# A change to a kernel

A Trainium2 kernel in raw Bass. Each change is traced through the code before it is run; then its result is given, and at the end why.

## The inputs

From the reference program:

~~~python
kernel_name = 'mk_flamingo_gated_d1_seqx_r2_c4f081'
~~~

The reference program's inputs, by name, type and shape:

~~~text
x: float32 [8, 100, 1024]
ctx_512: float32 [8, 722, 256]
g_xattn: float32 [1]
g_ffn: float32 [1]
L0_xattn_Wq: float32 [1024, 1024]
L0_xattn_Wkv_expand: float32 [2048, 256]
L0_xattn_Wout: float32 [1024, 1024]
L0_ffn_w1: float32 [4096, 1024]
L0_ffn_w2: float32 [1024, 4096]
~~~

## The kernel

This version passes the check below. Parts that the changes do not touch are left out, as marked.

~~~python
from contextlib import ExitStack
import concourse.bass as bass
from concourse import mybir
# ... lines 4 to 10 stand in the diff
P = 128
B, S, H = 8, 100, 1024
L = 256
HD = 64
F = 4096
N = B * S
HALF = N // 2
HB = B // 2
KC = H // P
LC = L // P
FC = F // P
LN_EPS = 1e-5
# ... lines 23 to 54 stand in the diff
        k_T = region_h[:, 2 * N:4 * N].rearrange("p (r t) -> p r t", r=2)
        v_rows = region_h[0:S, 4 * N:4 * N + 2 * B * P].rearrange("p (r b f) -> p r b f", r=2, b=B)
        xc_rows = region_h[0:S, 0:HB * H].rearrange("p (b f) -> p b f", b=HB)
        xi_rows = region_h[0:S, HB * H:HB * H + H].bitcast(I16).rearrange("p (r f) -> p r f", r=2)
# ... lines 59 to 61 left out
        NSM = 3
# ... lines 63 to 66 left out
        region_c = sb("region_c", [P, LC * N], F32)
        ctx_sb = region_c[:].rearrange("p (c t) -> p c t", c=LC)
# ... lines 69 to 78 left out
        diag = sb("diag", [S, 2, HALF], F32)
        ident = sb("ident", [P, P], F32)
        ident_b = sb("ident_b", [P, P], BF16)
        ones = sb("ones", [P, P], F32)
# ... lines 83 to 88 stand in the diff
        srcp = sb("srcp", [S, 2, HB], F32)
        gates = sb("gates", [P, 2], F32)
# ... lines 91 to 130 stand in the diff
            p, i = divmod(n, NTILE)
            return (0, 12, 22, 34)[p] + i // (PER, PER, PER, 2)[p]
        tiles_of = {}
# ... lines 134 to 136 left out
        LAST_SLOT = slot_of(NT - 1)
# ... lines 138 to 154 left out
                        10: [("root", 1)], 12: [("round", 4)], 13: [("round", 5)], 14: [("xq", 4)],
                        15: [("round", 6)], 16: [("xq", 5)], 17: [("round", 7)], 18: [("xq", 6)], 19: [("xq", 7)],
                        20: [("d", 1)]}
# ... lines 158 to 180 stand in the diff
                    sp.dma_start(stage[:, n % NSTAGE, :], (w1, w2)[p // 2][i]).then_inc(stage_in[n % NSTAGE], 16)
            for half in range(2):
                for o in range(KC):
                    u = KC * half + o
                    sp.wait_ge(y_added, u + 1)
                    sp.dma_start(out_t[o, :, half * HALF:(half + 1) * HALF], y_sb[:, u % 2, :])\
                        .then_inc(y_out[u % 2], 16)
            for r in range(2):
                sp.wait_ge(y_out[r], 16 * KC)
        @block.gpsimd
        def _(pool):
            pool.memset(ident[:], 0.0).then_inc(pool_own, 1)
            pool.memset(ident_b[:], 0.0).then_inc(pool_own, 1)
            pool.memset(mask[:], 0.0).then_inc(pool_own, 1)
            pool.memset(ones[:], 1.0).then_inc(consts_made, 1)
            pool.wait_ge(pool_own, 3)
            for m in (ident, ident_b):
                pool.affine_select(out=m[:], in_=m[:], compare_op=ALU.not_equal, fill=1.0, base=0,
                                   pattern=[[-1, P]], channel_multiplier=1).then_inc(consts_made, 1)
            pool.affine_select(out=mask[:], in_=mask[:], compare_op=ALU.is_ge, fill=NEG, base=0,
                               pattern=[[-1, S]], channel_multiplier=1).then_inc(consts_made, 1)
            def round_tile(n):
# ... lines 203 to 206 left out
                    pool.wait_ge(scale_done, p // 2 + 1)
                if t >= NWI:
# ... lines 209 to 214 stand in the diff
                    pool.wait_ge(max_done, s + 1)
                    nc.gpsimd.tensor_tensor(sm[:, r], sm[:, r], smax[:, s % 2, :].to_broadcast([S, HB, S]),
                                            ALU.subtract).then_inc(shifted, 1)
                tiles = [n for n in tiles_of.get(s, []) if n // NTILE % 2 == 1]
                for n in tiles[0:1]:
                    round_tile(n)
                if s < NGROUP:
# ... lines 222 to 227 stand in the diff
                pool.wait_ge(s_out, half + 1)
                for j in range(FC):
# ... lines 230 to 232 left out
                    nc.gpsimd.tensor_tensor(h, h, s_bc, ALU.mult).then_inc(h_mul, 1)
        @block.scalar
# ... lines 235 to 258 stand in the diff
                w = stage[:, n % NSTAGE, :]
# ... lines 260 to 272 stand in the diff
                    act.wait_ge(p_turned, g + 1)
                    if g >= 2:
                        act.wait_ge(pv_done, g - 1)
                    nc.scalar.copy(pT[:, g % 2, :], bank[5 + g % 2][0:S, 0:HALF]).then_inc(pT_out, 1)
# ... lines 277 to 289 stand in the diff
                        abs_tile(n)
            def centre(n):
                act.wait_ge(mean_done, n + 1)
                if n == 0:
                    act.wait_ge(pv_done, NGROUP)
                if n == HB:
                    act.wait_ge(xi_done, HB)
                for t in range(2):
                    ins = nc.scalar.activation(xc_rows[:, n % HB, t * 512:(t + 1) * 512],
                                               bank[3 + 2 * (n % 2) + t][0:S, :], ACT.Identity,
                                               bias=tiny[:, 7, n:n + 1])
                ins.then_inc(xc_done, 1)
            def ln2_root(half):
                act.wait_ge(ln2_var, half + 1)
                hs = slice(half * HB, (half + 1) * HB)
                root(tiny[:, 1, hs], tiny[:, 0, hs]).then_inc(ln2_sd, 1)
            def round_x(n):
# ... lines 307 to 309 left out
                nc.scalar.activation(xi_rows[:, n % 2, :], xc_rows[:, n % HB, :], ACT.Copy,
                                     scale=tiny[:, 5, n:n + 1]).then_inc(xi_done, 1)
            def copy_xq(n):
                act.wait_ge(xq_turned, n + 1)
                src = bank[7][:, 0:KC * S // 2].bitcast(BF16).rearrange("p (c t) -> p c t", c=KC)
                nc.scalar.copy(xq_T[:, :, n * S:(n + 1) * S], src).then_inc(xq_out, 1)
            def copy_d(half):
                act.wait_ge(d_done, half + 1)
                nc.scalar.copy(d_bc[:, half, :], bank[7][:, 0:HALF]).then_inc(d_out, 1)
            def gelu(half, j):
# ... lines 320 to 323 left out
                elif q == 0:
                    act.wait_ge(o_done, 2 * KC)
                nc.scalar.activation(h_ring[:, q % HSLOTS, :], bank[q % 3][:, 0:HALF], ACT.Gelu).then_inc(h_done, 1)
            def round_h(q):
# ... lines 328 to 332 left out
                nc.scalar.copy(hint[:, q % 2, :], h_ring[:, q % HSLOTS, :]).then_inc(h_int, 1)
            def copy_s(half):
# ... lines 335 to 340 left out
                nc.scalar.copy(e_bc[:, half, :], bank[4][:, 0:HALF]).then_inc(s_out, 1)
# ... lines 342 to 367 left out
        def _(dve):
            count = [0]
            def link(ins):
                count[0] += 1
                ins.then_inc(dve_own, 1)
                dve.wait_ge(dve_own, count[0])
            def masked_(ins):
                ins.then_inc(masked, 1)
                dve.wait_ge(masked, s + 1)
            def inv_root(hs):
                ve, sd, r, t = (tiny[:, i, hs] for i in range(4))
                link(nc.vector.reciprocal(r, sd))
                link(nc.vector.tensor_tensor(t, r, r, ALU.mult))
# ... lines 381 to 407 stand in the diff
                nc.vector.tensor_copy(v_rows[:, c % 2, half * HB:(half + 1) * HB, :],
                                      bank[u % 3][0:S, :].rearrange("p (b f) -> p b f", b=HB)).then_inc(v_out, 1)
            def clip_tile(n):
                p, i = divmod(n, NTILE)
                t = p // 2 * NTILE + i
                dve.wait_ge(w_int, t + 1)
                if t == 0:
                    dve.wait_ge(tr1_done, 2 * KC)
                if t == NTILE:
                    dve.wait_ge(proj_done, UNITS * KC)
                wq = (w1_q, w2_q)[p // 2]
                dst = wq[:, i] if p < 2 else wq[:, i // 4, i % 4 * KC:(i % 4 + 1) * KC]
                nc.vector.tensor_scalar(dst, wint[:, t % NWI, :].rearrange("p (k m) -> p k m", k=KC), 1.0, -1.0,
                                        ALU.min, ALU.max, saturate=False).then_inc(w_quant, 1)
            def sum_columns(w):
                dve.wait_ge(abs_done, NTILE * (w + 1))
                nc.vector.tensor_reduce(wtot[:, w, 0:1], wsum[:, w, :], AX.X, ALU.add).then_inc(sums_done, 1)
            def finish_scale(w):
                dve.wait_ge(tot_done, w + 1)
                link(nc.vector.tensor_scalar(wtot[:, w, 1:2], bank[7][:, 0:1], 1.0 / (F * H), Q_EPS,
                                             ALU.mult, ALU.max))
# ... lines 429 to 443 stand in the diff
                    dve.wait_ge(consts_made, 4)
                if s >= NSM:
                    dve.wait_ge(p_turned, s - NSM + 1)
                masked_(nc.vector.tensor_tensor(sm[:, r], bank[3 + s % 2][0:S, 0:HALF].rearrange("p (b k) -> p b k", b=HB),
                                             mask[:].unsqueeze(1).to_broadcast([S, HB, S]), ALU.add))
# ... lines 449 to 454 stand in the diff
                if s in SUM_SLOT:
                    sum_columns(SUM_SLOT[s])
                dve.wait_ge(exp_done, s + 1)
                link(nc.vector.tensor_reduce(ssum[:, s % 2, :], sm[:, r], AX.X, ALU.add))
                if s >= 2:
                    dve.wait_ge(normed, s - 1)
                nc.vector.reciprocal(srcp[:, s % 2, :], ssum[:, s % 2, :]).then_inc(rcp_done, 1)
            def gated_add(u):
                half, o = divmod(u, KC)
# ... lines 464 to 472 stand in the diff
                for t in range(2):
                    last = nc.vector.bn_stats(bn[:, n, t, :], bank[3 + 2 * (n % 2) + t][0:S, :])
                link(last)
                link(nc.vector.bn_aggr(mv[:, n, :], bn[:, n, :, :]))
                nc.vector.tensor_scalar(tiny[:, 7, n:n + 1], mv[:, n, 0:1], -1.0, None, ALU.mult).then_inc(mean_done, 1)
            def ln2_absmax(n):
                dve.wait_ge(xc_done, n + 1)
                link(nc.vector.tensor_reduce(tiny[:, 4, n:n + 1], xc_rows[:, n % HB, :], AX.X, ALU.max,
                                             apply_absolute_value=True))
            def ln2_var_step(half):
                hs = slice(half * HB, (half + 1) * HB)
                nc.vector.tensor_scalar(tiny[:, 0, hs], mv[:, hs, 1], LN_EPS, None, ALU.add).then_inc(ln2_var, 1)
            def ln2_scales(half):
                hs = slice(half * HB, (half + 1) * HB)
# ... lines 487 to 492 left out
                nc.vector.scalar_tensor_tensor(k, t, Q_MAX, r, ALU.mult, ALU.mult).then_inc(k_done, 1)
# ... lines 494 to 497 left out
            def spread(r, v):
                return nc.vector.tensor_tensor(diag[:, r, :].rearrange("p (b k) -> p b k", b=HB),
                                               ident[0:S, 0:S].unsqueeze(1).to_broadcast([S, HB, S]),
                                               v.to_broadcast([S, HB, S]), ALU.mult)
            def cast_x(n):
                dve.wait_ge(xi_done, n + 1)
# ... lines 504 to 510 stand in the diff
                if u == 1:
                    finish_scale(1)
                if u >= 2:
                    for n in tiles_of[34 + u - 2]:
                        clip_tile(n)
                o = u - KC
                if 1 <= o <= 4:
                    ln2_stats(o - 1)
                if 2 <= o <= 5:
# ... lines 520 to 525 left out
                    cast_x(1)
                if o == 6:
                    cast_x(2)
                if o == 7:
                    cast_x(3)
            for s in (48, 49):
                for n in tiles_of[s]:
                    clip_tile(n)
            def scale_block(q):
                dve.wait_ge(f1_done, q + 1)
                if q % FC == 0:
# ... lines 537 to 539 left out
            def run_max(g):
# ... lines 541 to 543 left out
                if g % (FC // HG) == 0:
                    if g:
                        dve.wait_ge(run_turned, 1)
                    nc.vector.tensor_reduce(run, h, AX.X, ALU.max, apply_absolute_value=True).then_inc(run_done, 1)
# ... lines 548 to 551 left out
            def cast_h(q):
                dve.wait_ge(h_int, q + 1)
                half, j = divmod(q, FC)
                if q == 0:
                    dve.wait_ge(xq_turned, B)
# ... lines 557 to 588 left out
            for u in range(2 * KC):
# ... lines 590 to 601 left out
                dve.wait_ge(y_scaled, u + 1)
                nc.vector.tensor_tensor(y, y, x2_T[:, o, half * HALF:(half + 1) * HALF], ALU.add).then_inc(y_added, 1)
# ... lines 604 to 650 stand in the diff
                for b in range(HB):
                    t = slice((half * HB + b) * S, (half * HB + b + 1) * S)
                    last = nc.tensor.matmul(bank[3 + g % 2][0:S, b * S:(b + 1) * S], q_T[rows, c % 2, t],
                                            k_T[rows, c % 2, t], start=True, stop=True)
                last.then_inc(scores_done, 1)
            def turn_p(g):
# ... lines 657 to 659 left out
                for b in range(HB):
                    last = nc.tensor.transpose(bank[5 + g % 2][0:S, b * S:(b + 1) * S], sm[:, g % NSM, b, :],
                                               ident[0:S, 0:S])
                last.then_inc(p_turned, 1)
            def weigh_v(g):
                c, half, h = g // 4, g // 2 % 2, g % 2
# ... lines 666 to 672 stand in the diff
                    last = nc.tensor.matmul(bank[7][HD * h:HD * (h + 1), b * S:(b + 1) * S],
                                            v_rows[:, c % 2, half * HB + b, HD * h:HD * (h + 1)],
# ... lines 675 to 698 stand in the diff
                    pe.wait_ge((masked, pT_out)[n], NGROUP)
                else:
                    pe.wait_ge(xc_done, n - 1)
                for c in range(KC):
                    last = nc.tensor.transpose(bank[3 + 2 * (n % 2) + c // 4][0:S, c % 4 * P:(c % 4 + 1) * P],
                                               x2_T[:, c, n * S:(n + 1) * S], ident[:])
                last.then_inc(x2_turned, 1)
            def turn_xq(n):
# ... lines 707 to 714 left out
                for c in range(KC):
                    last = nc.tensor.transpose(out[:, c * S:(c + 1) * S], xb_rows[:, n % 2, c * P:(c + 1) * P],
                                               ident_b[0:S, 0:S])
                last.then_inc(xq_turned, 1)
# ... lines 719 to 723 left out
            def hidden(q):
                half, j = divmod(q, FC)
                if q < 3:
                    pe.wait_ge(x2_out, 2 * KC)
# ... lines 728 to 733 left out
                for k in range(KC):
                    last = nc.tensor.matmul(bank[q % 3][:, 0:HALF], w1_q[:, j, k, :],
                                            xq_T[:, k, half * HALF:(half + 1) * HALF],
                                            start=(k == 0), stop=(k == KC - 1))
                last.then_inc(f1_done, 1)
            def turn_run(half):
                pe.wait_ge(run_done, FC // HG * (half + 1))
                for b in range(HB):
                    last = nc.tensor.transpose(bank[3][0:S, b * P:(b + 1) * P], run[:, b * S:(b + 1) * S], ident[:])
                last.then_inc(run_turned, 1)
# ... lines 744 to 748 left out
            def output(u):
# ... lines 750 to 759 left out
                for k in range(FC):
                    last = nc.tensor.matmul(bank[q % 3][:, 0:HALF], w2_q[:, o, k, :], hq[half][:, k, :],
                                            start=(k == 0), stop=(k == FC - 1))
# ... lines 763 to 786 stand in the diff
                    turn_x2(o)
                if o in (6, 7):
# ... lines 789 to 803 left out
def kernel(x, ctx_512, g_xattn, g_ffn, L0_xattn_Wq, L0_xattn_Wkv_expand, L0_xattn_Wout, L0_ffn_w1, L0_ffn_w2):
# ... lines 805 to 807 left out
    def a(v):
        return np.asarray(v)
    x, ctxs = a(x), a(ctx_512)
    def tiles(w):
        o, i = w.shape
        return w.reshape(o // P, P, i // P, P).transpose(0, 3, 2, 1)
    wkv = a(L0_xattn_Wkv_expand)
    arrays = {
# ... lines 816 to 823 stand in the diff
        "g_ffn": np.broadcast_to(a(g_ffn).reshape(1, 1), (P, 1)),
    }
    arrays["w1"] = arrays["w1"].reshape(FC, P, H)
# ... lines 827 to 830 left out
    out = nc.dram_tensor("out_t", (KC, P, N), F32, kind="ExternalOutput").ap()
# ... lines 832 to 835 left out
~~~

## The check

Each version is built for the chip and then run in the instruction-level simulator with its race detector on. The run must end, and the outputs must be finite and agree with the reference within bounds. A version can fail by a data race, a semaphore race, a deadlock, NaN or inf, wrong values, a read of memory that it has not written, or a refusal by the build. The simulator fills memory that was never written with NaN and refuses most reads of bytes that still belong to an earlier tile.

## Change 1, to the kernel above

~~~diff
--- before.py
+++ after.py
@@ -4,7 +4,9 @@
 F32 = mybir.dt.float32
 BF16 = mybir.dt.bfloat16
 F8 = mybir.dt.float8e4
+F16 = mybir.dt.float16
 I16 = mybir.dt.int16
+I32 = mybir.dt.int32
 ALU = mybir.AluOpType
 ACT = mybir.ActivationFunctionType
 AX = mybir.AxisListType
@@ -23,32 +25,40 @@
 Q_EPS = 1e-5
 Q_MAX = 127.0
 NEG = -3.0e38
+TINY = 1e-30
+EXPONENT = 0x7F800000
+TOP = 2.0 ** 14
+XN_SCALE = 2.0 ** 10
 NSTAGE = 4
 NTILE = FC
 NWI = 3
+NJOB = 2 * KC
 HG = 4
 HSLOTS = FC + HG
 NGROUP = 4 * KC
-def flamingo_layer(nc, x_tok, x_t, ctx_t, wqkv, wout, w1, w2, g_attn, g_ffn, out_t):
+def flamingo_layer(nc, x_tok, x_t, ctx_t, wq, wkv, wv, wout, w1, w2, g_attn, g_ffn, out_t):
     with ExitStack() as ctx:
         def sb(name, shape, dt):
             return ctx.enter_context(nc.sbuf_tensor(name, shape, dt))
         def sem(name):
             return ctx.enter_context(nc.semaphore(name))
         region_x = sb("region_x", [P, KC * N], F32)
-        xn_T = region_x[:].rearrange("p (c t) -> p c t", c=KC)
-        x2_T = xn_T
+        xn_T = region_x[:].bitcast(F16).rearrange("p (s c t) -> p s c t", s=2, c=KC)
+        x2_T = region_x[:].rearrange("p (c t) -> p c t", c=KC)
         region_aw = sb("region_aw", [P, max(KC * N + KC * H, HSLOTS * HALF)], F32)
-        attn_T = region_aw[:, 0:KC * N].rearrange("p (c t) -> p c t", c=KC)
-        wout_sb = region_aw[:, KC * N:KC * N + KC * H].rearrange("p (o k m) -> p o k m", o=KC, k=KC)
+        attn_T = region_aw[:, 0:KC * N].bitcast(F16).rearrange("p (s c t) -> p s c t", s=2, c=KC)
+        wout_p = region_aw[:, KC * N:KC * N + KC * H].bitcast(F16).rearrange("p (s o f) -> p s o f", s=2, o=KC)
+        wv_all = region_aw[:, 0:LC * H]
         h_ring = region_aw[:, 0:HSLOTS * HALF].rearrange("p (s t) -> p s t", s=HSLOTS)
         region_w1 = sb("region_w1", [P, B * H], F32)
         x_rows = region_w1[0:S, :].rearrange("p (b f) -> p b f", b=B)
         w1_q = region_w1[:].bitcast(F8).rearrange("p (j k m) -> p j k m", j=FC, k=KC)
         hq_b = region_w1[:, 0:FC * HALF // 2].bitcast(BF16).rearrange("p (j t) -> p j t", j=FC)
         region_w2 = sb("region_w2", [P, B * H], F32)
-        QKV_COLS = (KC + 2 * LC) * P
-        wqkv_sb = region_w2[:, 0:2 * QKV_COLS].rearrange("p (r k m) -> p r k m", r=2, m=P)
+        wq_raw = region_w2[:, 0:2 * H].rearrange("p (r f) -> p r f", r=2)
+        wkv_sb = region_w2[:, 2 * H:3 * H].rearrange("p (r k m) -> p r k m", r=2, m=P)
+        wq_p = region_w2[:, 3 * H:5 * H].bitcast(F16).rearrange("p (r s f) -> p r s f", r=2, s=2)
+        wout_raw = region_w2[:, 5 * H:8 * H].rearrange("p (r f) -> p r f", r=3)
         w2_q = region_w2[:].bitcast(F8).rearrange("p (o k m) -> p o k m", o=KC, k=FC)
         region_h = sb("region_h", [P, FC * HALF // 2], F32)
         q_T = region_h[:, 0:2 * N].rearrange("p (r t) -> p r t", r=2)
@@ -83,6 +93,8 @@
         mask = sb("mask", [S, S], F32)
         bn = sb("bn", [S, B, 2, 6], F32)
         mv = sb("mv", [S, B, 2], F32)
+        sums = sb("sums", [S, 2, B], F32)
+        scratch = region_h[0:S, 0:H]
         tiny = sb("tiny", [S, 8, B], F32)
         smax = sb("smax", [S, 2, HB], F32)
         ssum = sb("ssum", [S, 2, HB], F32)
@@ -91,40 +103,52 @@
         gt = sb("gt", [P, 2], F32)
         wsum = sb("wsum", [P, 2, NTILE], F32)
         wtot = sb("wtot", [P, 2, 4], F32)
+        wm = sb("wm", [P, NJOB + 2], F32)
+        wg = sb("wg", [P, NJOB + 2], F32)
+        ws = sb("ws", [P, NJOB + 1], F32)
+        wi = sb("wi", [P, NJOB + 1], F32)
         bank = [ctx.enter_context(nc.psum_tensor(f"bank{i}", [P, 512], F32)) for i in range(8)]
         x_in = [sem(f"x_in{b}") for b in range(B)]
-        ctx_in, g_in, wout_in, xT_in = (sem(n) for n in ("ctx_in", "g_in", "wout_in", "xT_in"))
+        ctx_in, g_in, xT_in = (sem(n) for n in ("ctx_in", "g_in", "xT_in"))
         y_out = [sem(f"y_out{r}") for r in range(2)]
-        wqkv_in = [sem(f"wqkv_in{r}") for r in range(2)]
+        wq_in = [sem(f"wq_in{r}") for r in range(2)]
+        wkv_in = [sem(f"wkv_in{r}") for r in range(2)]
+        wout_in = [sem(f"wout_in{r}") for r in range(3)]
+        wm_done, wg_done, ws_done, w_hi, w_lo, attn_lo, xn_hi, xn_lo, ln1_act, wv_in, v_wm, v_wg, v_ws, act_own = (
+            sem(n) for n in ("wm_done", "wg_done", "ws_done", "w_hi", "w_lo", "attn_lo", "xn_hi", "xn_lo",
+                             "ln1_act", "wv_in", "v_wm", "v_wg", "v_ws", "act_own"))
         stage_in = [sem(f"stage_in{r}") for r in range(NSTAGE)]
-        (consts_made, dve_own, act_own, pool_own, ln1_var, ln1_sd, x_normed, tr1_done, xn_act, xn_dve,
+        (consts_made, dve_own, pool_own, ln1_var, ln1_sd, x_normed, tr1_done,
          proj_done, qk_out, v_out, scores_done, masked, max_done, shifted, exp_done, rcp_done, normed,
          p_turned, pT_out, pv_done, attn_out, abs_done, sums_done, tot_done, scale_done, w_int, w_quant,
          o_done, x2_out, x2_turned, mean_done, xc_done, ln2_var, ln2_sd, k_done, xi_done, xb_done, xq_turned,
          xq_out, d_diag, d_done, d_out, f1_done, f1_scaled, h_done, run_done, run_turned, se_diag, se_done,
          s_out, h_mul, h_int, hq_done, f2_done, y_scaled, y_added, gate_done) = (sem(n) for n in (
-            "consts_made", "dve_own", "act_own", "pool_own", "ln1_var", "ln1_sd", "x_normed", "tr1_done",
-            "xn_act", "xn_dve", "proj_done", "qk_out", "v_out", "scores_done", "masked", "max_done", "shifted",
+            "consts_made", "dve_own", "pool_own", "ln1_var", "ln1_sd", "x_normed", "tr1_done",
+            "proj_done", "qk_out", "v_out", "scores_done", "masked", "max_done", "shifted",
             "exp_done", "rcp_done", "normed", "p_turned", "pT_out", "pv_done", "attn_out", "abs_done",
             "sums_done", "tot_done", "scale_done", "w_int", "w_quant", "o_done", "x2_out", "x2_turned",
             "mean_done", "xc_done", "ln2_var", "ln2_sd", "k_done", "xi_done", "xb_done", "xq_turned", "xq_out",
             "d_diag", "d_done", "d_out", "f1_done", "f1_scaled", "h_done", "run_done", "run_turned", "se_diag",
             "se_done", "s_out", "h_mul", "h_int", "hq_done", "f2_done", "y_scaled", "y_added", "gate_done"))
         UNITS = 6
-        SLOT_UNITS = [(0,), (1,), (2, 3), (4, 5)]
+        SLOT_UNITS = [(0, 1), (2, 3), (4,), (5,)]
         def proj_bank_free(e, u):
             if u < 3:
-                if u == 0:
-                    e.wait_ge(xn_act, KC)
-                    e.wait_ge(xn_dve, KC)
                 return
             c, i = divmod(u - 3, UNITS)
-            if c >= KC:
-                e.wait_ge(x2_out, u - 3 - KC * UNITS + 1)
-            elif i < 4:
-                e.wait_ge(qk_out, 4 * c + i + 1)
+            if i in (2, 3):
+                e.wait_ge(v_out, 2 * c + i - 1)
             else:
-                e.wait_ge(v_out, 2 * c + i - 3)
+                e.wait_ge(qk_out, 4 * c + (i if i < 2 else i - 2) + 1)
+        job_slot = {4 * (c - 2): c for c in range(2, KC)} | {9 + 2 * o: KC + o for o in range(KC)}
+        ORDER = [0, 1] + [job_slot[t] for t in sorted(job_slot)]
+        AT = {job: n for n, job in enumerate(ORDER)}
+        def job_data(job):
+            if job < KC:
+                return wq_raw[:, job % 2], wq_p[:, job % 2], wq_in[job % 2], 16 * (job // 2 + 1)
+            o = job - KC
+            return wout_raw[:, o % 3], wout_p[:, :, o], wout_in[o % 3], 16 * (o // 3 + 1)
         NT = 4 * NTILE
         PER = 3
         def slot_of(n):
@@ -158,23 +182,40 @@
         block = ctx.enter_context(nc.Block())
         @block.sync
         def _(sp):
-            for b in range(HB):
+            def load_wq(c):
+                if c >= 2:
+                    sp.wait_ge(w_lo, AT[c - 2] + 1)
+                sp.dma_start(wq_raw[:, c % 2], wq[c]).then_inc(wq_in[c % 2], 16)
+            def load_wkv(c):
+                if c >= 2:
+                    sp.wait_ge(proj_done, UNITS * (c - 2) + 4)
+                sp.dma_start(wkv_sb[:, c % 2], wkv[c]).then_inc(wkv_in[c % 2], 16)
+            def load_wout(o):
+                if o >= 3:
+                    sp.wait_ge(w_lo, AT[KC + o - 3] + 1)
+                sp.dma_start(wout_raw[:, o % 3], wout[o]).then_inc(wout_in[o % 3], 16)
+            load_wkv(0)
+            sp.dma_start(ctx_sb[:], ctx_t).then_inc(ctx_in, 16)
+            for b in range(2):
                 sp.dma_start(x_rows[:, b, :], x_tok[b]).then_inc(x_in[b], 16)
-            sp.dma_start(ctx_sb[:], ctx_t).then_inc(ctx_in, 16)
-            sp.dma_start(wqkv_sb[:, 0], wqkv[0]).then_inc(wqkv_in[0], 16)
-            for b in range(HB, B):
+            load_wq(0)
+            for b in range(2, B):
                 sp.dma_start(x_rows[:, b, :], x_tok[b]).then_inc(x_in[b], 16)
-            sp.dma_start(wqkv_sb[:, 1], wqkv[1]).then_inc(wqkv_in[1], 16)
+            load_wq(1)
+            load_wkv(1)
+            sp.dma_start(wv_all, wv).then_inc(wv_in, 16)
             sp.dma_start(gates[:, 0:1], g_attn).then_inc(g_in, 16)
             sp.dma_start(gates[:, 1:2], g_ffn).then_inc(g_in, 16)
+            load_wq(2)
+            load_wq(3)
             for s in range(LAST_SLOT + 1):
-                if s % 4 == 0 and 2 <= s // 4 + 1 < KC:
-                    c = s // 4 + 1
-                    sp.wait_ge(proj_done, UNITS * (c - 1))
-                    sp.dma_start(wqkv_sb[:, c % 2], wqkv[c]).then_inc(wqkv_in[c % 2], 16)
-                if 12 <= s < 12 + KC:
-                    o = s - 12
-                    sp.dma_start(wout_sb[:, o], wout[o]).then_inc(wout_in, 16)
+                c, i = s // 4 + 2, s % 4
+                if i == 2 and c < KC:
+                    load_wkv(c)
+                if i == 3 and c + 2 < KC:
+                    load_wq(c + 2)
+                if s >= 6 and s % 2 == 0 and (s - 6) // 2 < KC:
+                    load_wout((s - 6) // 2)
                 for n in tiles_of.get(s, []):
                     p, i = divmod(n, NTILE)
                     stage_free(sp, n)
@@ -209,6 +250,16 @@
                     pool.wait_ge(w_quant, t - NWI + 1)
                 nc.gpsimd.tensor_scalar(wint[:, t % NWI, :], stage[:, n % NSTAGE, :], wtot[:, p // 2, 2:3], 0.0,
                                         ALU.mult, ALU.add).then_inc(w_int, 1)
+            def spread_max(job):
+                n = AT[job]
+                pool.wait_ge(wm_done, n + 1)
+                nc.gpsimd.partition_all_reduce(wg[:, job:job + 1], wm[:, job:job + 1], P,
+                                               bass.bass_isa.ReduceOp.max).then_inc(wg_done, 1)
+            spread_max(0)
+            spread_max(1)
+            pool.wait_ge(v_wm, 1)
+            nc.gpsimd.partition_all_reduce(wg[:, NJOB:NJOB + 2], wm[:, NJOB:NJOB + 2], P,
+                                           bass.bass_isa.ReduceOp.max).then_inc(v_wg, 1)
             for s in range(LAST_SLOT + 1):
                 if s < NGROUP:
                     r = s % NSM
@@ -222,6 +273,8 @@
                     pool.wait_ge(rcp_done, s + 1)
                     nc.gpsimd.tensor_tensor(sm[:, r], sm[:, r], srcp[:, s % 2, :].to_broadcast([S, HB, S]),
                                             ALU.mult).then_inc(normed, 1)
+                if s in job_slot:
+                    spread_max(job_slot[s])
                 for n in tiles[1:]:
                     round_tile(n)
             for half in range(2):
@@ -235,24 +288,44 @@
         def _(act):
             def root(dst, src):
                 return nc.scalar.activation(dst, src, ACT.Sqrt)
-            for half in range(2):
+            def ln1_sums(b):
+                act.wait_ge(x_in[b], 16)
+                if b > 1:
+                    act.wait_ge(ln1_act, b // 2)
+                nc.scalar.activation(scratch, x_rows[:, b, :], ACT.Copy, accum_out=sums[:, 0, b:b + 1])\
+                    .then_inc(act_own, 1)
+                act.wait_ge(act_own, b // 2 * 2 + 1)
+                nc.scalar.mul(tiny[:, 7, b:b + 1], sums[:, 0, b:b + 1], -1.0 / H).then_inc(act_own, 1)
+                act.wait_ge(act_own, b // 2 * 2 + 2)
+                nc.scalar.activation(scratch, x_rows[:, b, :], ACT.Square, bias=tiny[:, 7, b:b + 1],
+                                     accum_out=sums[:, 1, b:b + 1]).then_inc(ln1_act, 1)
+            def ln1_root(half):
                 act.wait_ge(ln1_var, half + 1)
                 root(tiny[:, 1, half * HB:(half + 1) * HB], tiny[:, 0, half * HB:(half + 1) * HB]).then_inc(ln1_sd, 1)
-            for half in range(2):
-                for c in range(0, KC, 2):
-                    act.wait_ge(tr1_done, half * KC + c + 1)
-                    nc.scalar.copy(xn_T[:, c, half * HALF:(half + 1) * HALF], bank[c][:, 0:HALF]).then_inc(xn_act, 1)
-            act.wait_ge(g_in, 32)
-            nc.scalar.activation(gt[:], gates[:], ACT.Tanh).then_inc(gate_done, 1)
+            def copy_xn(m):
+                half, c = divmod(m, KC)
+                act.wait_ge(tr1_done, m + 1)
+                nc.scalar.copy(xn_T[:, 0, c, half * HALF:(half + 1) * HALF], bank[3 + m % 5][:, 0:HALF])\
+                    .then_inc(xn_hi, 1)
+            def split_hi(job):
+                raw, pair, _, _ = job_data(job)
+                act.wait_ge(ws_done, AT[job] + 1)
+                if 2 <= job < KC:
+                    act.wait_ge(proj_done, UNITS * (job - 1))
+                nc.scalar.activation(pair[:, 0], raw, ACT.Copy, scale=ws[:, job:job + 1]).then_inc(w_hi, 1)
             def copy_unit(c, i):
                 u = UNITS * c + i
                 half = i % 2
                 act.wait_ge(proj_done, u + 1)
-                dst = (q_T, k_T)[i // 2]
                 if c >= 2:
                     act.wait_ge(scores_done, 4 * (c - 1))
-                nc.scalar.mul(dst[:, c % 2, half * HALF:(half + 1) * HALF], bank[u % 3][:, 0:HALF],
-                              (HD ** -0.5, 1.0)[i // 2]).then_inc(qk_out, 1)
+                t = slice(half * HALF, (half + 1) * HALF)
+                if i < 2:
+                    ins = nc.scalar.copy(k_T[:, c % 2, t], bank[u % 3][:, 0:HALF])
+                else:
+                    ins = nc.scalar.activation(q_T[:, c % 2, t], bank[u % 3][:, 0:HALF], ACT.Copy,
+                                               scale=wi[:, c:c + 1])
+                ins.then_inc(qk_out, 1)
             def abs_tile(n):
                 p, i = divmod(n, NTILE)
                 stage_wait(act, n)
@@ -260,13 +333,29 @@
                 if p // 2 * NTILE + i > 0:
                     act.wait_ge(abs_done, p // 2 * NTILE + i)
                 nc.scalar.activation(w, w, ACT.Abs, accum_out=wsum[:, p // 2, i:i + 1]).then_inc(abs_done, 1)
-            for i in range(4):
-                copy_unit(0, i)
+            ln1_sums(1)
+            copy_unit(0, 0)
+            copy_unit(0, 1)
+            ln1_sums(3)
+            ln1_root(0)
+            split_hi(0)
+            ln1_sums(5)
+            for m in range(KC):
+                copy_xn(m)
+            ln1_sums(7)
+            copy_unit(0, 4)
+            ln1_root(1)
+            for m in range(KC, 2 * KC):
+                copy_xn(m)
+            split_hi(1)
+            copy_unit(0, 5)
+            act.wait_ge(g_in, 32)
+            nc.scalar.activation(gt[:], gates[:], ACT.Tanh).then_inc(gate_done, 1)
             for s in range(LAST_SLOT + 1):
                 c = s // 4 + 1
                 if c < KC:
                     for i in SLOT_UNITS[s % 4]:
-                        if i < 4:
+                        if i not in (2, 3):
                             copy_unit(c, i)
                 if 1 <= s <= NGROUP:
                     g = s - 1
@@ -277,13 +366,17 @@
                 if 3 <= s <= NGROUP + 1 and s % 2 == 1:
                     q = (s - 3) // 2
                     act.wait_ge(pv_done, 2 * q + 2)
-                    nc.scalar.copy(attn_T[:, q // 2, (q % 2) * HALF:(q % 2 + 1) * HALF], bank[7][:, 0:HALF])\
-                        .then_inc(attn_out, 1)
+                    if q == 0:
+                        act.wait_ge(v_ws, 1)
+                    nc.scalar.activation(attn_T[:, 0, q // 2, (q % 2) * HALF:(q % 2 + 1) * HALF], bank[7][:, 0:HALF],
+                                         ACT.Copy, scale=ws[:, NJOB:NJOB + 1]).then_inc(attn_out, 1)
                 if s < NGROUP:
                     act.wait_ge(shifted, s + 1)
                     nc.scalar.activation(sm[:, s % NSM], sm[:, s % NSM], ACT.Exp).then_inc(exp_done, 1)
-                if s == 26:
-                    act.wait_ge(proj_done, UNITS * (KC - 1) + 2)
+                if s - 1 in job_slot:
+                    split_hi(job_slot[s - 1])
+                if s == 28:
+                    act.wait_ge(proj_done, UNITS * KC)
                     act.dma_start(x2_T, x_t).then_inc(xT_in, 16)
                 for n in tiles_of.get(s, []):
                     if n // NTILE % 2 == 0:
@@ -381,27 +474,76 @@
                 link(nc.vector.tensor_tensor(t, t, ve, ALU.mult))
                 link(nc.vector.tensor_scalar(t, t, -0.5, 1.5, ALU.mult, ALU.add))
                 link(nc.vector.tensor_tensor(r, r, t, ALU.mult))
-            for half in range(2):
+            def largest(job):
+                raw, _, arrived, value = job_data(job)
+                dve.wait_ge(arrived, value)
+                nc.vector.tensor_reduce(wm[:, job:job + 1], raw, AX.X, ALU.max, apply_absolute_value=True)\
+                    .then_inc(wm_done, 1)
+            def power_below(v):
+                link(nc.vector.tensor_scalar(v, v, TINY, None, ALU.max))
+                link(nc.vector.tensor_scalar(v.bitcast(I32), v.bitcast(I32), EXPONENT, None, ALU.bitwise_and))
+            def scale(job):
+                dve.wait_ge(wg_done, AT[job] + 1)
+                g = wg[:, job:job + 1]
+                power_below(g)
+                link(nc.vector.reciprocal(ws[:, job:job + 1], g))
+                if job < KC:
+                    nc.vector.tensor_scalar(wi[:, job:job + 1], g, HD ** -0.5 / (TOP * XN_SCALE), None, ALU.mult)
+                else:
+                    if job == KC:
+                        dve.wait_ge(gate_done, 1)
+                    link(nc.vector.tensor_scalar(wi[:, job:job + 1], g, 1.0 / TOP, wi[:, NJOB:NJOB + 1],
+                                                 ALU.mult, ALU.mult))
+                    nc.vector.tensor_tensor(wi[:, job:job + 1], wi[:, job:job + 1], gt[:, 0:1], ALU.mult)
+                nc.vector.tensor_scalar(ws[:, job:job + 1], ws[:, job:job + 1], TOP, None, ALU.mult).then_inc(ws_done, 1)
+            def split_lo(job):
+                raw, pair, _, _ = job_data(job)
+                dve.wait_ge(w_hi, AT[job] + 1)
+                nc.vector.scalar_tensor_tensor(pair[:, 1], raw, ws[:, job:job + 1], pair[:, 0],
+                                               ALU.mult, ALU.subtract).then_inc(w_lo, 1)
+            def v_magnitudes():
+                dve.wait_ge(ctx_in, 16)
+                dve.wait_ge(wv_in, 16)
+                nc.vector.tensor_reduce(wm[:, NJOB:NJOB + 1], region_c[:], AX.X, ALU.max, apply_absolute_value=True)
+                nc.vector.tensor_reduce(wm[:, NJOB + 1:NJOB + 2], wv_all, AX.X, ALU.max, apply_absolute_value=True)\
+                    .then_inc(v_wm, 1)
+            def attn_scale():
+                dve.wait_ge(v_wg, 1)
+                g = wg[:, NJOB:NJOB + 1]
+                link(nc.vector.scalar_tensor_tensor(g, g, float(L), wg[:, NJOB + 1:NJOB + 2], ALU.mult, ALU.mult))
+                power_below(g)
+                link(nc.vector.reciprocal(ws[:, NJOB:NJOB + 1], g))
+                nc.vector.tensor_scalar(wi[:, NJOB:NJOB + 1], g, 1.0 / TOP, None, ALU.mult)
+                nc.vector.tensor_scalar(ws[:, NJOB:NJOB + 1], ws[:, NJOB:NJOB + 1], TOP, None, ALU.mult)\
+                    .then_inc(v_ws, 1)
+            def ln1_stats(b):
+                dve.wait_ge(x_in[b], 16)
+                for t in range(2):
+                    last = nc.vector.bn_stats(bn[:, b, t, :], x_rows[:, b, t * 512:(t + 1) * 512])
+                link(last)
+                link(nc.vector.bn_aggr(mv[:, b, :], bn[:, b, :, :]))
+            def ln1_norm(half):
                 hs = slice(half * HB, (half + 1) * HB)
-                for b in range(half * HB, (half + 1) * HB):
-                    dve.wait_ge(x_in[b], 16)
-                    for t in range(2):
-                        last = nc.vector.bn_stats(bn[:, b, t, :], x_rows[:, b, t * 512:(t + 1) * 512])
-                    link(last)
-                    link(nc.vector.bn_aggr(mv[:, b, :], bn[:, b, :, :]))
-                nc.vector.tensor_scalar(tiny[:, 0, hs], mv[:, hs, 1], LN_EPS, None, ALU.add).then_inc(ln1_var, 1)
+                even, odd = (slice(half * HB + i, (half + 1) * HB, 2) for i in range(2))
+                nc.vector.tensor_scalar(tiny[:, 7, even], mv[:, even, 0], -1.0, None, ALU.mult)
+                nc.vector.tensor_scalar(tiny[:, 0, even], mv[:, even, 1], LN_EPS, None, ALU.add)
+                dve.wait_ge(ln1_act, HB // 2 * (half + 1))
+                nc.vector.tensor_scalar(tiny[:, 0, odd], sums[:, 1, odd], 1.0 / H, LN_EPS, ALU.mult, ALU.add)\
+                    .then_inc(ln1_var, 1)
                 dve.wait_ge(ln1_sd, half + 1)
                 inv_root(hs)
+                link(nc.vector.tensor_scalar(tiny[:, 2, hs], tiny[:, 2, hs], XN_SCALE, None, ALU.mult))
                 for b in range(half * HB, (half + 1) * HB):
-                    nc.vector.tensor_scalar(x_rows[:, b, :], x_rows[:, b, :], mv[:, b, 0:1], tiny[:, 2, b:b + 1],
-                                            ALU.subtract, ALU.mult).then_inc(x_normed, 1)
-            for half in range(2):
-                for c in range(1, KC, 2):
-                    dve.wait_ge(tr1_done, half * KC + c + 1)
-                    nc.vector.tensor_copy(xn_T[:, c, half * HALF:(half + 1) * HALF], bank[c][:, 0:HALF])\
-                        .then_inc(xn_dve, 1)
+                    nc.vector.tensor_scalar(x_rows[:, b, :], x_rows[:, b, :], tiny[:, 7, b:b + 1], tiny[:, 2, b:b + 1],
+                                            ALU.add, ALU.mult).then_inc(x_normed, 1)
+            def xn_low(m):
+                half, c = divmod(m, KC)
+                t = slice(half * HALF, (half + 1) * HALF)
+                dve.wait_ge(xn_hi, m + 1)
+                nc.vector.tensor_tensor(xn_T[:, 1, c, t], bank[3 + m % 5][:, 0:HALF], xn_T[:, 0, c, t], ALU.subtract)\
+                    .then_inc(xn_lo, 1)
             def copy_v(c, half):
-                u = UNITS * c + 4 + half
+                u = UNITS * c + 2 + half
                 dve.wait_ge(proj_done, u + 1)
                 if c >= 2:
                     dve.wait_ge(pv_done, 4 * (c - 1))
@@ -429,15 +571,40 @@
                 link(nc.vector.reciprocal(wtot[:, w, 2:3], wtot[:, w, 1:2]))
                 nc.vector.tensor_scalar(wtot[:, w, 3:4], wtot[:, w, 1:2], 1.0 / Q_MAX, None, ALU.mult)\
                     .then_inc(scale_done, 1)
-            for half in range(2):
-                copy_v(0, half)
+            ln1_stats(0)
+            largest(0)
+            ln1_stats(2)
+            ln1_norm(0)
+            scale(0)
+            copy_v(0, 0)
+            copy_v(0, 1)
+            ln1_stats(4)
+            split_lo(0)
+            for m in range(KC):
+                xn_low(m)
+            ln1_stats(6)
+            ln1_norm(1)
+            largest(1)
+            for m in range(KC, 2 * KC):
+                xn_low(m)
+            scale(1)
+            v_magnitudes()
+            split_lo(1)
+            attn_scale()
+            def attn_low(q):
+                dve.wait_ge(attn_out, q + 1)
+                c, t = q // 2, slice(q % 2 * HALF, (q % 2 + 1) * HALF)
+                nc.vector.scalar_tensor_tensor(attn_T[:, 1, c, t], bank[7][:, 0:HALF], ws[:, NJOB:NJOB + 1],
+                                               attn_T[:, 0, c, t], ALU.mult, ALU.subtract).then_inc(attn_lo, 1)
             for s in range(NGROUP):
                 c = s // 4 + 1
                 if SUM_SLOT.get(s - 1) is not None:
                     finish_scale(SUM_SLOT[s - 1])
-                if s % 4 == 3 and c < KC:
+                if s % 4 == 1 and c < KC:
                     for half in range(2):
                         copy_v(c, half)
+                if s >= 4 and s % 2 == 0:
+                    attn_low((s - 4) // 2)
                 r = s % NSM
                 dve.wait_ge(scores_done, s + 1)
                 if s == 0:
@@ -449,6 +616,12 @@
                 if s >= 2:
                     dve.wait_ge(shifted, s - 1)
                 nc.vector.tensor_reduce(smax[:, s % 2, :], sm[:, r], AX.X, ALU.max).then_inc(max_done, 1)
+                if s in job_slot:
+                    largest(job_slot[s])
+                if s - 1 in job_slot:
+                    scale(job_slot[s - 1])
+                if s - 2 in job_slot:
+                    split_lo(job_slot[s - 2])
                 for n in tiles_of.get(s - 1, []):
                     if n // NTILE % 2 == 1:
                         clip_tile(n)
@@ -464,9 +637,9 @@
                 dve.wait_ge(o_done, u + 1)
                 if u == 0:
                     dve.wait_ge(xT_in, 16)
-                    dve.wait_ge(gate_done, 1)
                 x2 = x2_T[:, o, half * HALF:(half + 1) * HALF]
-                nc.vector.scalar_tensor_tensor(x2, bank[u % 3][:, 0:HALF], gt[:, 0:1], x2, ALU.mult, ALU.add)\
+                nc.vector.scalar_tensor_tensor(x2, bank[u % 3][:, 0:HALF], wi[:, KC + o:KC + o + 1], x2,
+                                               ALU.mult, ALU.add)\
                     .then_inc(x2_out, 1)
             def ln2_stats(n):
                 dve.wait_ge(x2_turned, n + 1)
@@ -504,7 +677,10 @@
                 if n >= 2:
                     dve.wait_ge(xq_turned, n - 1)
                 nc.vector.tensor_copy(xb_rows[:, n % 2, :], xi_rows[:, n % 2, :]).then_inc(xb_done, 1)
+            attn_low(2 * KC - 2)
             for u in range(2 * KC):
+                if u == 3:
+                    attn_low(2 * KC - 1)
                 gated_add(u)
                 if u == 0:
                     sum_columns(1)
@@ -604,47 +780,56 @@
         @block.tensor
         def _(pe):
             pe.wait_ge(consts_made, 4)
-            for half in range(2):
+            def turn_x(half):
                 pe.wait_ge(x_normed, HB * (half + 1))
                 for c in range(KC):
-                    if half:
-                        pe.wait_ge((xn_act, xn_dve)[c % 2], c // 2 + 1)
+                    m = half * KC + c
+                    if m >= 5:
+                        pe.wait_ge(xn_lo, m - 4)
                     for b in range(HB):
-                        last = nc.tensor.transpose(bank[c][:, b * S:(b + 1) * S],
+                        last = nc.tensor.transpose(bank[3 + m % 5][:, b * S:(b + 1) * S],
                                                    x_rows[:, half * HB + b, c * P:(c + 1) * P], ident[0:S, 0:S])
                     last.then_inc(tr1_done, 1)
-            def half_of(v, half):
-                return v[..., half * HALF:(half + 1) * HALF]
+            def split_product(out, w, x, ks, first, final):
+                for k in ks:
+                    wk = [w[:, p, k * P:(k + 1) * P] for p in range(2)]
+                    xk = [x[:, p, k] for p in range(2)]
+                    for n, (a, b) in enumerate(((0, 0), (0, 1), (1, 0))):
+                        last = nc.tensor.matmul(out, wk[a], xk[b], start=(k == first and n == 0),
+                                                stop=(k == final and n == 2))
+                return last
             def project(c, i):
                 u = UNITS * c + i
                 half = i % 2
                 proj_bank_free(pe, u)
+                w = wkv_sb[:, c % 2]
+                t = slice(half * HALF, (half + 1) * HALF)
                 if i == 0:
-                    pe.wait_ge(wqkv_in[c % 2], 16 * (c // 2 + 1))
-                if u == 2:
-                    pe.wait_ge(ctx_in, 16)
-                w = wqkv_sb[:, c % 2]
+                    pe.wait_ge(wkv_in[c % 2], 16 * (c // 2 + 1))
+                    if c == 0:
+                        pe.wait_ge(ctx_in, 16)
                 if i < 2:
-                    for k in range(KC):
-                        last = nc.tensor.matmul(bank[u % 3][:, 0:HALF], w[:, k, :],
-                                                xn_T[:, k, half * HALF:(half + 1) * HALF],
-                                                start=(k == 0), stop=(k == KC - 1))
+                    for k in range(LC):
+                        last = nc.tensor.matmul(bank[u % 3][:, 0:HALF], w[:, k, :], ctx_sb[:, k, t],
+                                                start=(k == 0), stop=(k == LC - 1))
                 elif i < 4:
-                    for k in range(LC):
-                        last = nc.tensor.matmul(bank[u % 3][:, 0:HALF], w[:, KC + k, :],
-                                                ctx_sb[:, k, half * HALF:(half + 1) * HALF],
-                                                start=(k == 0), stop=(k == LC - 1))
-                else:
                     for b in range(HB):
                         n = half * HB + b
                         for k in range(LC):
                             last = nc.tensor.matmul(bank[u % 3][0:S, b * P:(b + 1) * P],
-                                                    ctx_sb[:, k, n * S:(n + 1) * S], w[:, KC + LC + k, :],
+                                                    ctx_sb[:, k, n * S:(n + 1) * S], w[:, LC + k, :],
                                                     start=(k == 0), stop=(k == LC - 1))
+                else:
+                    pe.wait_ge(w_lo, AT[c] + 1)
+                    if c == 0:
+                        pe.wait_ge(xn_lo, KC * (half + 1))
+                    last = split_product(bank[u % 3][:, 0:HALF], wq_p[:, c % 2], xn_T[:, :, :, t], range(KC), 0, KC - 1)
                 last.then_inc(proj_done, 1)
             def scores(g):
                 c, half, h = g // 4, g // 2 % 2, g % 2
                 pe.wait_ge(qk_out, 4 * c + 3 + half)
+                if g == 0:
+                    pe.wait_ge(xn_lo, 2 * KC)
                 if g >= 2:
                     pe.wait_ge(masked, g - 1)
                 rows = slice(HD * h, HD * (h + 1))
@@ -666,7 +851,7 @@
                 pe.wait_ge(pT_out, g + 1)
                 pe.wait_ge(v_out, 2 * c + half + 1)
                 if h == 0 and g:
-                    pe.wait_ge(attn_out, g // 2)
+                    pe.wait_ge(attn_lo, g // 2)
                 if g - 10 in (0,):
                     pe.wait_ge(scale_done, 1)
                 for b in range(HB):
@@ -675,24 +860,23 @@
                                             pT[:, g % 2, b * S:(b + 1) * S], start=True, stop=True)
                 last.then_inc(pv_done, 1)
             def total(w, groups):
-                pe.wait_ge(attn_out, groups)
+                pe.wait_ge(attn_lo, groups)
                 pe.wait_ge(sums_done, w + 1)
                 nc.tensor.matmul(bank[7][:, 0:1], ones[:], wtot[:, w, 0:1], start=True, stop=True).then_inc(tot_done, 1)
-            def out_proj(u):
+            def out_proj(u, ks=range(KC)):
                 half, o = divmod(u, KC)
-                pe.wait_ge(attn_out, 2 * KC - 1 + half)
-                if u == 0:
-                    pe.wait_ge(wout_in, 16 * KC)
-                if u < 3:
-                    pe.wait_ge(v_out, 2 * KC)
-                    pe.wait_ge(qk_out, 4 * KC)
-                else:
-                    pe.wait_ge(x2_out, u - 2)
-                for k in range(KC):
-                    last = nc.tensor.matmul(bank[u % 3][:, 0:HALF], wout_sb[:, o, k, :],
-                                            attn_T[:, k, half * HALF:(half + 1) * HALF],
-                                            start=(k == 0), stop=(k == KC - 1))
-                last.then_inc(o_done, 1)
+                if 0 in ks:
+                    pe.wait_ge(w_lo, NJOB)
+                    if u < 3:
+                        pe.wait_ge(v_out, 2 * KC)
+                        pe.wait_ge(qk_out, 4 * KC)
+                    else:
+                        pe.wait_ge(x2_out, u - 2)
+                pe.wait_ge(attn_lo, 2 * ks[-1] + 1 + half)
+                last = split_product(bank[u % 3][:, 0:HALF], wout_p[:, :, o],
+                                     attn_T[:, :, :, half * HALF:(half + 1) * HALF], ks, 0, KC - 1)
+                if KC - 1 in ks:
+                    last.then_inc(o_done, 1)
             def turn_x2(n):
                 pe.wait_ge(x2_out, KC * (n // HB + 1))
                 if n < 2:
@@ -763,24 +947,35 @@
                     if u == 1 and k == KC:
                         spread_se(1)
                 last.then_inc(f2_done, 1)
-            for i in range(UNITS):
+            for i in range(4):
                 project(0, i)
+            turn_x(0)
+            project(0, 4)
+            turn_x(1)
+            project(0, 5)
             for s in range(NGROUP + 2):
                 c = s // 4 + 1
                 if c < KC:
                     for i in SLOT_UNITS[s % 4]:
                         project(c, i)
+                if 28 <= s < 31:
+                    out_proj(s - 28, range(KC - 1))
                 if s < NGROUP:
                     scores(s)
-                else:
-                    out_proj(s - NGROUP)
+                if s == NGROUP:
+                    out_proj(0, range(KC - 1, KC))
                 if 1 <= s <= NGROUP:
                     turn_p(s - 1)
+                if s == NGROUP:
+                    out_proj(1, range(KC - 1, KC))
+                    out_proj(2, range(KC - 1, KC))
                 if s >= 2:
                     weigh_v(s - 2)
+                if s == NGROUP:
+                    out_proj(3)
                 if s in SUM_SLOT:
                     total(SUM_SLOT[s], (s - 1) // 2)
-            for u in range(2, 2 * KC):
+            for u in range(4, 2 * KC):
                 out_proj(u)
                 o = u - KC
                 if 0 <= o < HB:
@@ -816,8 +1011,10 @@
         "x_tok": x,
         "x_t": x.reshape(N, KC, P).transpose(2, 1, 0),
         "ctx_t": ctxs[:, :S].reshape(N, LC, P).transpose(2, 1, 0),
-        "wqkv": np.concatenate([tiles(a(L0_xattn_Wq)), tiles(wkv[:H]), tiles(wkv[H:])], axis=2),
-        "wout": tiles(a(L0_xattn_Wout)),
+        "wq": tiles(a(L0_xattn_Wq)).reshape(KC, P, H),
+        "wkv": np.concatenate([tiles(wkv[:H]), tiles(wkv[H:])], axis=2),
+        "wv": tiles(wkv[H:]).transpose(1, 0, 2, 3).reshape(P, LC * H),
+        "wout": tiles(a(L0_xattn_Wout)).reshape(KC, P, H),
         "w1": tiles(a(L0_ffn_w1)),
         "w2": tiles(a(L0_ffn_w2)).reshape(KC, P, 4, KC * P).transpose(0, 2, 1, 3),
         "g_attn": np.broadcast_to(a(g_xattn).reshape(1, 1), (P, 1)),
~~~

### Trace

1. Hunks, in order.
   - Header: F16, I32, EXPONENT, TOP, NJOB=16; `wqkv` becomes `wq`, `wkv`, `wv`.
   - region_x becomes an fp16 hi/lo `xn_T`. region_aw gets an fp16 `attn_T`, `wout_p` and `wv_all`. region_w2 gets `wq_raw`, `wkv_sb`, `wq_p` and `wout_raw`. `scratch` lies in region_h.
   - New `sums`, `wm`, `wg`, `ws`, `wi`; new semaphores `w_hi`, `w_lo`, `attn_lo`, `xn_hi`, `xn_lo`, `v_*`, `wm_done`, `wg_done`, `ws_done`; new `SLOT_UNITS`, `proj_bank_free`, `job_slot`, `ORDER`, `AT`.
   - SP: new load order. Pool: `spread_max`. ACT: LN1 sums, hi copies, scaled q and attention copies, x2_T load at s=28.
   - DVE: `largest`, `scale`, `split_lo`, `xn_low`, `attn_low`; `copy_v` moves to s%4==1.
   - PE: `turn_x` on banks 3 to 7, `split_product`, split `out_proj`; `weigh_v` and `total` wait on `attn_lo`. Host arrays follow.

2. Layout. `region_w2` has B*H = 8H columns: 0:2H raw, 2H:3H wkv, 3H:5H fp16 pairs, 5H:8H wout. It fits. `wout_p` needs 2*8*1024 halves, and 8192 fp32 columns supply 16384. Is `wv_all` (columns 0:2048) overwritten while read? The first `attn_T` write waits `v_ws`, which follows both DVE reduces through `v_wm` and `v_wg`. Closed there.

3. Job order. job_slot gives 0:2, 4:3, 8:4, 9:8, 11:9, 12:5, 13:10, 15:11, 16:6, 17:12, 19:13, 20:7, 21:14, 23:15. ORDER is 0,1,2,3,4,8,9,5,10,11,6,12,13,7,14,15, so AT[5]=7, AT[8]=5, AT[7]=13. DVE runs largest at s, scale at s+1 and split_lo at s+2, so w_lo counts in AT order.
   - Raw reuse: load_wq(4) at SP s=3 waits w_lo 3, from DVE s=2. load_wq(7) at s=15 waits w_lo 8, from DVE s=14. load_wout(3) at s=12 waits w_lo 6, from DVE s=11. Each producer lies in an earlier slot.
   - `wq_p` reuse: split_hi(3) at ACT s=5 waits proj_done 12, reached at PE s=3.

4. Projection banks. Unit i uses bank i%3. For u-3 at i=2 the wait is v_out 2c+1, at i=3 v_out 2c+2, at i=0 qk_out 4c+1, at i=5 qk_out 4c+4. These match the copy order k0, k1, q0, q1 and v0, v1.

5. Prologue. PE runs units 0 to 3, then turn_x(0), which waits x_normed 4. DVE ln1_norm(0) waits ln1_act 2, from ACT ln1_sums(1) and (3). ACT's copy_unit(0,0) and (0,1) between them need only wkv, ctx and `consts_made`. PE project(0,4) waits w_lo 1 and xn_lo 8. ACT ln1_sums(7) sits before copy_unit(0,4), and turn_x(1) follows that project. No cycle. Bank reuse: m=5 waits xn_lo 1, m=15 waits 11. scores(0) waits xn_lo 16 before banks 3 and 4 are reused.

6. Does ACT's q_T write at copy_unit(0,4) clash with `scratch` (columns 0:1024 of the same region)? Both writes come from ACT, and the Trainium skill's PSUM page calls the ScalarE queue strict FIFO. The remaining question is only how strictly the detector treats two ordered writes of one engine; this is a small open risk.

7. copy_v at s=5 (c=2) waits pv_done 4. weigh_v(3) runs at PE s=5 after scores(5), which needs masked 4, and turn_p(4), which needs normed 5. Both come from DVE work of s=4 or earlier, so DVE does not wait on itself here.

8. Attention copies. ACT writes hi for q at s=2q+3; DVE runs attn_low(q) at s=2q+4; PE's weigh_v(2q+2), at s=2q+4, waits attn_lo q+1. For q=0: ACT s=3 needs pv_done 2 (PE s=3), DVE s=4 issues attn_low(0) before its mask work, and PE s=4 proceeds. Closed for `weigh_v`.

9. `total` also moved to attn_lo: `pe.wait_ge(attn_lo, groups)`, called as `total(SUM_SLOT[s], (s - 1) // 2)`. SUM_SLOT's definition is left out, but printed lines fix its first key. `if g - 10 in (0,): pe.wait_ge(scale_done, 1)` makes weigh_v(10), at PE s=12, the first bank 7 writer held for the scale.
   - Key 12 would put total(0) after weigh_v(10), which itself waits for scale_done 1, so it cannot be 12.
   - Key 10 would put total(0) after weigh_v(8), overwriting that pair's bank 7 column 0 before ACT copies it, which a passing kernel does not do.
   - Pass 0's tiles end at slot 31//3 = 10, and sum_columns needs all 32. Key 9 would stop DVE at s=9 before slot 10's abs tiles could run.
   The key is 11, with groups = 5.

10. Who supplies attn_lo 5? attn_low(4), by `attn_low((s - 4) // 2)`, at DVE s=12. Up to then DVE has issued attn_low(0) to (3), at s=4, 6, 8 and 10, so the count is 4. Does anything in DVE s=12 precede it? The body opens with `if SUM_SLOT.get(s - 1) is not None: finish_scale(SUM_SLOT[s - 1])`. At s=12, s-1=11, so finish_scale(0) runs first, and it begins `dve.wait_ge(tot_done, w + 1)`, that is tot_done 1.

11. Following the loop: DVE at s=12 waits tot_done 1. Only total(0)'s matmul increments that, and PE at s=11 waits attn_lo 5 before issuing it. The fifth increment is attn_low(4), behind finish_scale(0) in DVE's in-order stream. No other line increments attn_lo. Before the change `total` waited attn_out 5, supplied by ACT at s=11 from pv_done 10, which needs nothing from DVE s=12. The cycle is therefore new, and it does not depend on timing.

12. Remaining places. The x2_T load at s=28 waits proj_done 48, after the last xn_T read. out_proj(0, range(7)) at PE s=28 waits attn_lo 13, from DVE s=28 before its mask, and w_lo 16 from DVE s=25. The tail's attn_low(14) precedes gated_add(0). w2 clips wait proj_done 48, and the wout_raw reads precede them on DVE. No second fault stands out.

13. Weighing. The `scratch` overlap is only a possible detector complaint. The PE and DVE cycle at slots 11 and 12 occurs on every schedule. The forecast is that the run stops with PE on attn_lo 5 and DVE on tot_done 1.

Verdict before the run: it deadlocks (chance of passing: 4 in 100).

### Result

The version failed with a data race.

~~~text
RaceCondition: Single-core race (core 0)
WRITE(region_h) without proper synchronization with prior op WRITE(region_h) which is Activation instruction #24, but this WRITE is only synchronized with Activation instructions through #23.
Prior Instruction I-942 : ACT Activation wait:S[act_own]>=8 out=[dt.float32@region_h_set:[[6400, 100], [1, 1024]], dt.float32@sums_set+15:[[16, 100], [1, 1]]] in=[dt.float32@region_w1_set+7168:[[8192, 100], [1, 1024]], dt.float32@tiny_set+63:[[64, 100], [1, 1]], 1, 0] func=ActivationFunctionType.Square  update:S[ln1_act]++1
Current Instruction I-944 : ACT Activation wait:S[proj_done]>=5 out=[dt.float32@region_h_set:[[6400, 128], [1, 400]]] in=[dt.float32@bank1_set:[[512, 128], [1, 400]], 0, dt.float32@wi_set:[[17, 128], [1, 1]], 0] func=ActivationFunctionType.Copy  update:S[qk_out]++1
~~~

## Trying a fix

Step 6: I-942 (#24, raising ln1_act to 4) must be waited for before I-944, synchronized only through #23. Steps 10 and 11: attn_low(4) must precede finish_scale(0). Likewise finish_scale(1), at u == 1, must follow attn_low(15), now at u == 3; key 33 is likely.

~~~diff
--- before.py
+++ after.py
@@ -344,4 +344,5 @@
                 copy_xn(m)
             ln1_sums(7)
+            act.wait_ge(ln1_act, B // 2)
             copy_unit(0, 4)
             ln1_root(1)
@@ -599,4 +600,6 @@
             for s in range(NGROUP):
                 c = s // 4 + 1
+                if s >= 4 and s % 2 == 0:
+                    attn_low((s - 4) // 2)
                 if SUM_SLOT.get(s - 1) is not None:
                     finish_scale(SUM_SLOT[s - 1])
@@ -604,6 +607,4 @@
                     for half in range(2):
                         copy_v(c, half)
-                if s >= 4 and s % 2 == 0:
-                    attn_low((s - 4) // 2)
                 r = s % NSM
                 dve.wait_ge(scores_done, s + 1)
@@ -680,5 +681,5 @@
             attn_low(2 * KC - 2)
             for u in range(2 * KC):
-                if u == 3:
+                if u == 1:
                     attn_low(2 * KC - 1)
                 gated_add(u)
~~~

ACT's four ln1_act increments precede the new wait, so it ends and covers every later q_T write. attn_low(4) needs only pv_done 10, issued before total(0). attn_low(15) needs weigh_v(31), behind out_proj(3), whose x2_out 1 comes from gated_add(0). Both totals then receive their attn_lo counts, 5 and 16. The remaining risk is an unprinted wait or numerical fault; a pass is likely. Chance of passing: 83 in 100.

The patched version passed the check.

The run confirms that the three edits together pass; none was tested alone, and the patched version was not run on a chip. The wait cures the overlap by the check's rule and gives up any start of `copy_unit(0, 4)` before the last Square ends. The second and third edits rest on `SUM_SLOT`, whose definition is left out; its keys 11 and 33 are inferred from printed lines. The forecast's "needs only pv_done 10" is false: `attn_low` waits by `dve.wait_ge(attn_out, q + 1)`, so it needs `attn_out` 5.

## Why change 1 failed

The rule, from the message: two ScalarE writes to the same bytes need, between them, a wait that shows the first one complete, or an explicit drain. Before the change no throwaway output lay in `region_h`. For the totals: a count awaited before a result must not be raised behind that result's own wait.

The Trainium skill's VectorE page reports stale same-engine reads after writes with no semaphore between them. Here the pair is two ScalarE writes in sequence, and no run shown tells whether a chip would be harmed by it.

The trace in hindsight. Step 6 found the right pair and rated it only "a small open risk": "Both writes come from ACT, and the Trainium skill's PSUM page calls the ScalarE queue strict FIFO". FIFO issue was taken for a wait that shows the first write complete. Step 13 repeated this as "only a possible detector complaint", and its forecast of where the run stops did not come about. The new code itself showed otherwise: `if b > 1: act.wait_ge(ln1_act, b // 2)` guards the Square against the next scratch write on the same engine, and `copy_unit` had no such wait.

Steps 9 to 11 hold on recount. That deadlock did not show, because the race stopped the simulation in the prologue. The patched version lacks it, but no run showed it alone.

Step 12's "No second fault stands out" missed a likely twin. By step 9's bank 7 argument `total(1)` falls at s=33 and needs `attn_lo` 16, while `finish_scale(1)` at u=1 preceded `attn_low(2 * KC - 1)` at u=3. The patched version calls that `attn_low` at u=1, ahead of `finish_scale(1)`. No run showed this twin either.

To carry over. When a change places a throwaway ScalarE output inside a live buffer, check that the first later write to those bytes, even on ScalarE itself, waits for a count raised by the last throwaway write itself, by later ScalarE compute, or by work that waited for such a count (on ScalarE itself an explicit drain serves too). Queue order on ScalarE does not supply this under the race detector.
